# A change to a kernel

A Trainium2 kernel in Tile for eight cores. Each change is traced through the code before it is run; then its result is given, and at the end why.

## The inputs

From the reference program:

~~~python
kernel_name = 'mk_adaln_d1_jaxref_r4_30316a'
~~~

The reference program's inputs, by name, type and shape, before any split over the cores:

~~~text
L0_attn_u: bfloat16 [4, 1024, 256]
L0_attn_Wq: bfloat16 [256, 256]
L0_attn_bq: bfloat16 [256]
L0_attn_Wk: bfloat16 [256, 256]
L0_attn_bk: bfloat16 [256]
L0_attn_Wv: bfloat16 [256, 256]
L0_attn_bv: bfloat16 [256]
L0_attn_ssm_k_kernel: bfloat16 [256, 512]
L0_attn_ssm_k_D: bfloat16 [256]
L0_attn_ssm_kernel: bfloat16 [32, 512]
L0_attn_D: bfloat16 [32]
L0_attn_Wo: bfloat16 [256, 256]
L0_attn_bo: bfloat16 [256]
L0_ffn_Wr: bfloat16 [256, 8]
L0_ffn_W1: bfloat16 [8, 256, 1024]
L0_ffn_W2: bfloat16 [8, 1024, 256]
L0_c: bfloat16 [4, 256]
L0_wmod: bfloat16 [256, 1536]
~~~

## The kernel

This version passes the check below.

~~~python
import concourse.bass as bass
from concourse import mybir
BF = mybir.dt.bfloat16
F32 = mybir.dt.float32
AF = mybir.ActivationFunctionType
ALU = mybir.AluOpType
AX = mybir.AxisListType
SYNC = mybir.DependencyInfo(mybir.DependencyClass.Sync, mybir.DependencyReason.DATA)
GROUP = [list(range(8))]
CAP = 96
NE = 8
def input_shard_spec():
    al = ("core_a", "core_b", "hbm")
    ab = ("core_a", "core_b")
    return {
        "L0_attn_u": (ab, "hbm", None),
        "L0_c": (ab, None),
        "L0_attn_ssm_k_kernel": (al, None),
        "L0_attn_ssm_k_D": (al,),
        "L0_attn_ssm_kernel": (al, None),
        "L0_attn_D": (al,),
        "L0_attn_bv": (al,),
        "L0_attn_bq": (al,),
    }
def kernel(tc, ins, outs):
    nc = tc.nc
    mm = nc.tensor.matmul
    def after(later, earlier):
        tc.add_manual_dep(later.ins, earlier.ins.name, SYNC, reason="DMA pacing")
    with tc.manual_schedule(engines={mybir.EngineType.PE}), tc.sbuf_pool(name="sb", bufs=1) as sb, tc.psum_pool(name="ps", bufs=4) as pp:
        atc = tc.sbuf_pool(name="at", bufs=1)
        at = atc.__enter__()
        wac = tc.sbuf_pool(name="wa", bufs=2)
        wa = wac.__enter__()
        def bank(tag="A", dt=F32):
            return pp.tile([128, 512 if dt == F32 else 1024], dt, tag="bank" + tag, name="bank" + tag,
                           bufs={"A": 4, "B": 2, "C": 2}[tag])
        kp = at.tile([36, 768], BF, name="kp")
        dd = at.tile([36, 1], BF, name="dd")
        mk = at.tile([36, 512], BF, name="mk")
        x = sb.tile([128, 4, 256], BF, name="x")
        nc.vector.memset(kp[:], 0.0)
        wz = sb.tile([128, 512], BF, name="wz")
        nc.vector.memset(wz[:], 0.0)
        nc.sync.dma_start(out=x[:], in_=ins["L0_attn_u"][0].rearrange("(k p) d -> p k d", p=128))
        nc.scalar.dma_start(out=mk[0:32], in_=ins["L0_attn_ssm_k_kernel"][:, :])
        nc.sync.dma_start(out=dd[0:32], in_=ins["L0_attn_ssm_k_D"][:, None])
        cT = sb.tile([128, 2], BF, name="cT")
        wmod = at.tile([128, 2, 1536], BF, name="wmod")
        wmv = ins["L0_wmod"][:, :].rearrange("(k p) f -> p k f", p=128)
        wn = {}
        for n in ("Wk", "Wv", "Wq", "Wo"):
            wn[n] = at.tile([128, 2, 256], BF, name="n" + n)
        def load_w(n):
            return nc.scalar.dma_start(out=wn[n][:], in_=ins["L0_attn_" + n][:, :].rearrange("(k p) d -> p k d", p=128))
        nc.sync.dma_start(out=cT[:], in_=ins["L0_c"][0].rearrange("(k p) -> p k", p=128))
        load_w("Wk")
        nc.scalar.preload_act_table_set("natural_log_exp_and_others")
        nc.sync.dma_start(out=mk[32:36], in_=ins["L0_attn_ssm_kernel"][:, :])
        nc.scalar.dma_start(out=wmod[:, :, 0:512], in_=wmv[:, :, 0:512])
        nc.sync.dma_start(out=dd[32:36], in_=ins["L0_attn_D"][:, None])
        bia = sb.tile([128, 4, 256], BF, name="bia")
        wr = sb.tile([128, 2, 8], BF, name="wr")
        def load_b(j, n):
            src = ins["L0_attn_" + n]
            nc.scalar.dma_start(out=bia[:, j, :], in_=src[None, :].broadcast_to([128, 256]))
        load_b(0, "bk")
        load_w("Wv")
        load_w("Wq")
        bvq = sb.tile([128, 2, 32], BF, name="bvq")
        nc.scalar.dma_start(out=bvq[:, 0, :], in_=ins["L0_attn_bv"][None, :].broadcast_to([128, 32]))
        nc.scalar.dma_start(out=bvq[:, 1, :], in_=ins["L0_attn_bq"][None, :].broadcast_to([128, 32]))
        def warm(n):
            b_ = bank("B")
            for _ in range(n):
                mm(b_[:], wz[:, 0:128], wz[:], start=True, stop=True)
        kpd = nc.dram_tensor("kpd", [36, 768], BF)
        nc.vector.tensor_copy(kp[0:32, 127:639], mk[0:32])
        nc.vector.tensor_tensor(kp[0:32, 127:128], mk[0:32, 0:1], dd[0:32], op=ALU.add)
        nc.sync.dma_start(out=kpd[0:32, :], in_=kp[0:32])
        nc.scalar.copy(kp[32:36, 128:640], mk[32:36, ::-1])
        nc.gpsimd.tensor_tensor(kp[32:36, 639:640], mk[32:36, 0:1], dd[32:36], op=ALU.add)
        nc.sync.dma_start(out=kpd[32:36, :], in_=kp[32:36])
        T1 = at.tile([128, 32, 640], BF, name="T1")
        T2 = at.tile([128, 4, 640], BF, name="T2")
        kpt = kpd[:, :].tensor
        chain = []
        def paced(out, in_, depth=3):
            i_ = nc.sync.dma_start(out=out, in_=in_)
            if len(chain) >= depth:
                after(i_, chain[-depth])
            chain.append(i_)
            return i_
        def toep(dst, row, n):
            return paced(dst, bass.AP(tensor=kpt, offset=row * 768, ap=[[1, 128], [768, n], [1, 640]]))
        for i in range(4):
            toep(T1[:, 2 * i:2 * i + 2, :], 2 * i, 2)
        toep(T2[:, 0:2], 32, 2)
        toep(T2[:, 2:4], 34, 2)
        for i in range(4, 8):
            toep(T1[:, 2 * i:2 * i + 2, :], 2 * i, 2)
        for i in range(8, 16):
            toep(T1[:, 2 * i:2 * i + 2, :], 2 * i, 2)
        paced(wmod[:, :, 512:1024], wmv[:, :, 512:1024])
        paced(wmod[:, :, 1024:1536], wmv[:, :, 1024:1536])
        paced(wn["Wo"][:], ins["L0_attn_Wo"][:, :].rearrange("(k p) d -> p k d", p=128))
        W1 = sb.tile([128, NE, 2, 1024], BF, name="W1")
        W2 = sb.tile([128, NE, 8, 256], BF, name="W2")
        for e in range(NE):
            paced(W1[:, e], ins["L0_ffn_W1"][e].rearrange("(k p) f -> p k f", p=128), 2)
            paced(W2[:, e], ins["L0_ffn_W2"][e].rearrange("(k p) f -> p k f", p=128), 2)
        IJ = sb.tile([128, 256], BF, name="IJ")
        ones = sb.tile([128, 128], BF, name="ones")
        tri = sb.tile([128, 128], BF, name="tri")
        eps = sb.tile([128, 1], F32, name="eps")
        nc.gpsimd.memset(IJ[:], 0.0)
        nc.gpsimd.affine_select(out=IJ[:, 0:128], in_=IJ[:, 0:128], compare_op=ALU.not_equal, fill=1.0,
                                base=0, pattern=[[-1, 128]], channel_multiplier=1)
        nc.gpsimd.affine_select(out=IJ[:, 128:256], in_=IJ[:, 128:256], compare_op=ALU.not_equal, fill=1.0,
                                base=-127, pattern=[[1, 128]], channel_multiplier=1)
        nc.gpsimd.dma_start(out=bia[:, 3, :], in_=ins["L0_attn_bo"][None, :].broadcast_to([128, 256]))
        nc.gpsimd.dma_start(out=wr[:], in_=ins["L0_ffn_Wr"][:, :].rearrange("(k p) e -> p k e", p=128))
        nc.vector.memset(ones[:], 1.0)
        nc.vector.memset(eps[:], 1e-5)
        nc.gpsimd.affine_select(out=tri[:], in_=ones[:], compare_op=ALU.is_gt, fill=0.0,
                                base=0, pattern=[[1, 128]], channel_multiplier=-1)
        iof = sb.tile([128, CAP], F32, name="iof")
        io = sb.tile([128, CAP], BF, name="io")
        nc.gpsimd.iota(iof[:], pattern=[[1, CAP]], base=0, channel_multiplier=0, allow_small_or_imprecise_dtypes=True)
        nc.gpsimd.tensor_copy(io[:], iof[:])
        tie = sb.tile([128, 2, 8], F32, name="tie")
        nc.gpsimd.iota(tie[:], pattern=[[0, 2], [1, 8]], base=0, channel_multiplier=0, allow_small_or_imprecise_dtypes=True)
        nc.gpsimd.tensor_scalar(tie[:], tie[:], -(2.0 ** -16), None, op0=ALU.mult)
        th = sb.tile([128, 2], F32, name="th")
        sil = sb.tile([128, 2], F32, name="sil")
        nc.vector.tensor_scalar(th[:], cT[:], -1.0, 80.0, op0=ALU.mult, op1=ALU.min)
        nc.scalar.activation(th[:], th[:], AF.Exp)
        nc.vector.tensor_scalar(th[:], th[:], 1.0, None, op0=ALU.add)
        nc.vector.reciprocal(th[:], th[:])
        nc.vector.tensor_tensor(sil[:], cT[:], th[:], op=ALU.mult)
        s3 = sb.tile([128, 3, 2], BF, name="s3")
        nc.vector.tensor_copy(s3[:, 0], sil[:])
        modc = sb.tile([128, 8], F32, name="modc")
        def mod_cols(j0, dst):
            ps_ = bank("B")
            for i in range(4):
                j, h = j0 + i // 2, i % 2
                for k in range(2):
                    mm(ps_[:, i:i + 1], wmod[:, k, j * 256 + h * 128:j * 256 + h * 128 + 128], s3[:, 0, k:k + 1],
                       start=(k == 0), stop=(k == 1))
            nc.vector.tensor_copy(modc[:, dst:dst + 2], ps_[:, 0:2])
            nc.vector.tensor_scalar(modc[:, dst + 2:dst + 4], ps_[:, 2:4], 1.0, None, op0=ALU.add)
        WT = {}
        def transpose_w(dst, blocks):
            pt = bank("B", BF)
            for i, blk in enumerate(blocks):
                nc.tensor.transpose(pt[:, i * 128:i * 128 + 128], blk, IJ[:, 0:128])
            nc.scalar.copy(dst[:], pt[:, 0:512].rearrange("p (a b) -> p a b", a=2))
        warm(7)
        for n in ("Wk", "Wv", "Wq"):
            WT[n] = at.tile([128, 2, 256], BF, name="T" + n)
            transpose_w(WT[n], [wn[n][:, eh, dh * 128:dh * 128 + 128] for dh in range(2) for eh in range(2)])
            if n == "Wk":
                warm(3)
        mod_cols(0, 0)
        def layernorm(src, dst, nm, ks):
            st = sb.tile([128, 4, 6], F32, name="st" + nm)
            mv = sb.tile([128, 4, 2], F32, name="mv" + nm)
            rs = sb.tile([128, 4], F32, name="rs" + nm)
            for k in ks:
                nc.vector.bn_stats(st[:, k, :], src[:, k, :])
                nc.vector.bn_aggr(mv[:, k, :], st[:, k, :])
            a, b = ks[0], ks[-1] + 1
            nc.scalar.activation(rs[:, a:b], mv[:, a:b, 1], AF.Ln, bias=eps[:])
            nc.scalar.activation(rs[:, a:b], rs[:, a:b], AF.Exp, scale=-0.5)
            for k in ks:
                nc.vector.tensor_scalar(dst[:, k, :], src[:, k, :], mv[:, k, 0:1], rs[:, k:k + 1],
                                        op0=ALU.subtract, op1=ALU.mult)
        z1 = at.tile([128, 4, 256], BF, name="z1")
        hT = at.tile([128, 2, 4, 2, 128], BF, name="hT")
        layernorm(x, z1, "1a", (0, 1))
        layernorm(x, z1, "1b", (2, 3))
        for kp_ in range(2):
            for dh in range(2):
                b_ = bank()
                for k2 in range(2):
                    k = kp_ * 2 + k2
                    mm(b_[:, k2 * 256:k2 * 256 + 256], z1[:, k, dh * 128:dh * 128 + 128], IJ[:], start=True, stop=True)
                o = hT[:, dh, 2 * kp_:2 * kp_ + 2]
                i_ = b_[:].rearrange("p (a b c) -> p a b c", a=2, b=2)
                if dh:
                    nc.vector.tensor_scalar(o, i_, modc[:, 2 + dh:3 + dh], modc[:, dh:dh + 1], op0=ALU.mult, op1=ALU.add)
                else:
                    nc.scalar.activation(o, i_, AF.Identity, scale=modc[:, 2 + dh:3 + dh], bias=modc[:, dh:dh + 1])
        ks_ = at.tile([128, 8, 4, 32], BF, name="ks")
        vs_ = at.tile([128, 8, 4, 64], BF, name="vs")
        kr = at.tile([128, 8, 4, 32], BF, name="kr")
        vr = at.tile([128, 8, 4, 64], BF, name="vr")
        def a2a(o, i, pat="R P S F -> S P R F", stream=None):
            with tc.collective(replica_groups=GROUP, shared_outs=[o], sems=1, stream=stream) as cc:
                (r,) = cc.sems
                inc = cc.remote_dma_broadcast_einops(o, i, remote_sem=r, rearrange=pat)
                cc.wait_inc(r, inc, acquire=[o])
        for j, (n, v) in enumerate((("Wk", 1), ("Wv", 0), ("Wq", 1))):
            for kp_ in range(2):
                b_ = bank()
                for k2 in range(2):
                    k = kp_ * 2 + k2
                    o = b_[:, k2 * 256:k2 * 256 + 256]
                    for dh in range(2):
                        mm(o, hT[:, dh, k, v, :], WT[n][:, dh, :], start=(dh == 0), stop=(dh == 1))
                if j == 0:
                    for k2 in range(2):
                        nc.vector.tensor_tensor(ks_[:, :, 2 * kp_ + k2, :],
                                                b_[:, k2 * 256:k2 * 256 + 256].rearrange("p (s c) -> p s c", s=8),
                                                bia[:, j, :].rearrange("p (s c) -> p s c", s=8), op=ALU.add)
                else:
                    eng = nc.scalar.copy if kp_ == 0 else nc.vector.tensor_copy
                    eng(vs_[:, :, 2 * kp_:2 * kp_ + 2, 32 * (j - 1):32 * j].rearrange("p s k c -> p k s c"),
                        b_[:].rearrange("p (k s c) -> p k s c", k=2, s=8))
            if j == 0:
                a2a(kr[:].rearrange("p s k c -> p s (k c)"), ks_[:].rearrange("p s k c -> p s (k c)"), stream="k")
        a2a(vr[:].rearrange("p s k c -> p s (k c)"), vs_[:].rearrange("p s k c -> p s (k c)"))
        kv_ = kr[:].rearrange("p (b h) k c -> p b (h k) c", b=4)
        vv_ = vr[:].rearrange("p (b h) k c -> p b (h k) c", b=4)
        v2 = at.tile([128, 32, 4, 8], BF, name="v2")
        q2 = at.tile([128, 2, 32, 4, 2, 2], BF, name="q2")
        k2 = at.tile([128, 32, 32], BF, name="k2")
        kvt = at.tile([128, 4, 8, 8, 32], BF, name="kvt")
        y2 = sb.tile([128, 2, 8, 2, 4, 8], BF, name="y2")
        yr = sb.tile([128, 2, 2, 8, 32], BF, name="yr")
        def kconv(hh):
            b_ = bank("C")
            bv = b_[:, 0:256].rearrange("p (c b i) -> p c b i", c=8, b=4)
            for cc_ in range(8):
                c = hh * 8 + cc_
                for d in range(5):
                    mm(bv[:, cc_, :, d:8], T1[:, c, 128 * d:128 * d + 128], kv_[:, :, 0:8 - d, c],
                       start=(d == 0), stop=(d == 4))
            nc.scalar.copy(k2[:, hh * 8:hh * 8 + 8, :], b_[:, 0:256].rearrange("p (c b) -> p c b", c=8))
            hs = slice(hh * 8, hh * 8 + 8)
            nc.vector.tensor_tensor(v2[:, hs].rearrange("p c b i -> p (b i) c"),
                                    vv_[:, :, :, hs].rearrange("p b i c -> p (b i) c"),
                                    bvq[:, 0, None, hs].broadcast_to([128, 32, 8]), op=ALU.add)
            for p in range(2):
                nc.gpsimd.tensor_tensor(q2[:, p, hs].rearrange("p c b h k -> p (b h) k c"),
                                        vr[:, :, 2 * p:2 * p + 2, 32 + hh * 8:40 + hh * 8],
                                        bvq[:, None, None, 1, hs].broadcast_to([128, 8, 2, 8]), op=ALU.add)
            nc.vector.tensor_tensor(kvt[:, hh], k2[:, hh * 8:hh * 8 + 8, None, :].broadcast_to([128, 8, 8, 32]),
                                    v2[:, None, hh * 8:hh * 8 + 8].rearrange("p o c b i -> p o c (b i)").broadcast_to([128, 8, 8, 32]),
                                    op=ALU.mult)
        PARTS = {0: [(0, [0, 1, 4, 5]), (1, [1]), (1, [4, 5]), (2, [4, 5]), (3, [4, 5]), (4, [4, 5])],
                 1: [(0, [2, 3, 6, 7]), (1, [2, 3, 6, 7]), (2, [2, 3, 6, 7]), (3, [3]), (3, [6, 7]), (4, [6, 7])]}
        def conv(hh, p):
            yb = wa.tile([128, 8, 8, 16], BF, tag="yb", name="yb")
            kvv = kvt[:, hh].rearrange("p a c (b i) -> p (a c b) i", b=4)
            kv4 = kvt[:, hh].rearrange("p a c (b h k) -> p (a c b) h k", b=4, h=2)
            for n in range(2):
                b_ = bank()
                bv = b_[:].rearrange("p (m h k) -> p m h k", h=2, k=2)
                rows = slice(n * 128, n * 128 + 128)
                mms = PARTS[p]
                for ii, (d, blks) in enumerate(mms):
                    l_ = T2[:, hh, 128 * (4 - d):128 * (4 - d) + 128]
                    h0, k0 = blks[0] // 4, blks[0] % 4 % 2
                    if len(blks) == 4:
                        o = bv
                        r_ = kv4[:, rows, :, blks[0] - d:blks[0] - d + 2]
                    elif len(blks) == 2:
                        o = bv[:, :, h0, :]
                        r_ = kvv[:, rows, blks[0] - d:blks[0] - d + 2]
                    else:
                        o = bv[:, :, h0, k0]
                        r_ = kvv[:, rows, blks[0] - d]
                    mm(o, l_, r_, start=(ii == 0), stop=(ii == len(mms) - 1))
                nc.scalar.copy(yb[:, 4 * n:4 * n + 4], b_[:].rearrange("p (a c i) -> p a c i", a=4, c=8))
                if n == 0:
                    yield
            qb = q2[:, p, hh * 8:hh * 8 + 8].rearrange("p a b h k -> p a (b h k)")[:, :, None, :]
            nc.vector.tensor_tensor(yb[:], yb[:], qb.broadcast_to([128, 8, 8, 16]), op=ALU.mult)
            t4 = wa.tile([128, 4, 8, 16], BF, tag="t4", name="t4")
            nc.vector.tensor_tensor(t4[:], yb[:, 0:4], yb[:, 4:8], op=ALU.add)
            t2 = wa.tile([128, 2, 8, 16], BF, tag="t2", name="t2")
            nc.vector.tensor_tensor(t2[:], t4[:, 0:2], t4[:, 2:4], op=ALU.add)
            nc.vector.tensor_tensor(y2[:, p, :, :, hh, :].rearrange("p s k n -> p n (s k)"), t2[:, 0], t2[:, 1], op=ALU.add)
        def run(g, n=99):
            for _ in range(n):
                if next(g, "end") == "end":
                    return
        def send_y(p):
            a2a(yr[:, p], y2[:, p].rearrange("p s k h n -> p s k (h n)"), "R P S K F -> S P K R F")
        gab = sb.tile([128, 512], F32, name="gab")
        gmx = at.tile([128, 512], F32, name="gmx")
        xb = sb.tile([128, 4, 256], F32, name="xb")
        WoT = sb.tile([128, 2, 256], BF, name="WoT")
        wop = at.tile([128, 2, 32, 8], BF, name="wop")
        rem = sb.tile([128, 2], F32, name="rem")
        sbc = at.tile([128, 6, 128], BF, name="sbc")
        def prep():
            for i in range(1, 3):
                nc.vector.tensor_tensor(sil[:] if i == 2 else rem[:], rem[:] if i == 2 else sil[:], s3[:, i - 1], op=ALU.subtract)
                nc.vector.tensor_copy(s3[:, i], sil[:] if i == 2 else rem[:])
            nc.vector.tensor_copy(sbc[:], s3[:].rearrange("p a b -> p (a b)")[:, :, None].broadcast_to([128, 6, 128]))
            mod_cols(3, 4)
            gps = bank("B")
            for i, j in enumerate((2, 5)):
                for m in range(6):
                    mm(gps[:, i * 256:i * 256 + 256], sbc[:, m, :], wmod[:, m % 2, j * 256:j * 256 + 256],
                       start=(m == 0), stop=(m == 5))
            nc.scalar.activation(gmx[:], gps[:], AF.Abs, scale=2.0)
            nc.vector.tensor_scalar(gab[:], gps[:], 0.0, 0.5, op0=ALU.is_ge, op1=ALU.subtract)
            nc.vector.scalar_tensor_tensor(gab[:], gmx[:], 0.5, gab[:], op0=ALU.max, op1=ALU.mult)
            nc.gpsimd.tensor_copy(wop[:], wn["Wo"][:].rearrange("p e (n h) -> p e h n", n=8))
            nc.gpsimd.tensor_tensor(gmx[:, 0:256], bia[:, 3, :], gab[:, 0:256], op=ALU.mult)
            nc.gpsimd.tensor_tensor(xb[:], x[:], gmx[:, None, 0:256].broadcast_to([128, 4, 256]), op=ALU.add)
            transpose_w(WoT, [wop[:, eh, 16 * g:16 * g + 16, :].rearrange("p h n -> p (h n)") for g in range(2) for eh in range(2)])
        x1 = sb.tile([128, 4, 256], F32, name="x1")
        z2 = sb.tile([128, 4, 256], BF, name="z2")
        yT = sb.tile([128, 2, 2, 2, 128], BF, name="yT")
        h2T = sb.tile([128, 2, 2, 2, 128], BF, name="h2T")
        lg = sb.tile([128, 4, 8], F32, name="lg")
        mx8 = sb.tile([128, 4, 8], F32, name="mx8")
        ex = sb.tile([128, 4, 8], F32, name="ex")
        sm = sb.tile([128, 4], F32, name="sm")
        mask = sb.tile([128, 4, 8], BF, name="mask")
        gate = sb.tile([128, 4, 8], F32, name="gate")
        pos = sb.tile([128, 4, 8], F32, name="pos")
        def middle(p):
            kk = slice(2 * p, 2 * p + 2)
            b_ = bank("B")
            for g in range(2):
                for k2_ in range(2):
                    mm(b_[:, (g * 2 + k2_) * 128:(g * 2 + k2_) * 128 + 128],
                       yr[:, p, k2_, 4 * g:4 * g + 4, :].rearrange("p r c -> p (r c)"), IJ[:, 128:256], start=True, stop=True)
            nc.scalar.copy(yT[:, p], b_[:].rearrange("p (g a b) -> p g a b", g=2, a=2))
            yield
            b_ = bank("B")
            for k2_ in range(2):
                o = b_[:, k2_ * 256:k2_ * 256 + 256]
                for g in range(2):
                    mm(o, yT[:, p, g, k2_, :], WoT[:, g, :], start=(g == 0), stop=(g == 1))
            nc.vector.tensor_tensor(x1[:, kk], b_[:].rearrange("p (a b) -> p a b", a=2),
                                    gab[:, None, 0:256].broadcast_to([128, 2, 256]), op=ALU.mult)
            nc.vector.tensor_tensor(x1[:, kk], x1[:, kk], xb[:, kk], op=ALU.add)
            layernorm(x1, z2, f"2{p}", (2 * p, 2 * p + 1))
            yield
            b_ = bank("B", BF)
            for dh in range(2):
                for k2_ in range(2):
                    nc.tensor.transpose(b_[:, (dh * 2 + k2_) * 128:(dh * 2 + k2_) * 128 + 128],
                                        z2[:, 2 * p + k2_, dh * 128:dh * 128 + 128], IJ[:, 0:128])
            i_ = b_[:, 0:512].rearrange("p (g a b) -> p g a b", g=2, a=2)
            nc.vector.tensor_scalar(h2T[:, p, 0], i_[:, 0], modc[:, 6:7], modc[:, 4:5], op0=ALU.mult, op1=ALU.add)
            nc.scalar.activation(h2T[:, p, 1], i_[:, 1], AF.Identity, scale=modc[:, 7:8], bias=modc[:, 5:6])
            yield
            lps = bank("B")
            for k2_ in range(2):
                for dh in range(2):
                    mm(lps[:, k2_ * 8:k2_ * 8 + 8], h2T[:, p, dh, k2_, :], wr[:, dh, :], start=(dh == 0), stop=(dh == 1))
            sh = [128, 2, 8]
            nc.vector.tensor_tensor(lg[:, kk], lps[:, 0:16].rearrange("p (a b) -> p a b", a=2), tie[:], op=ALU.add)
            for k2_ in range(2):
                nc.vector.max(mx8[:, 2 * p + k2_, :], lg[:, 2 * p + k2_, :])
            nc.vector.tensor_tensor(mask[:, kk], lg[:, kk], mx8[:, kk, 1:2].broadcast_to(sh), op=ALU.is_ge)
            yield
            pps = bank("B")
            mf = mask[:, kk].rearrange("p a b -> p (a b)")
            mm(pps[:, 0:16], tri[:], mf, start=True, stop=False)
            mm(pps[:, 8:16], ones[:], mf[:, 0:8], start=False, stop=True)
            nc.vector.scalar_tensor_tensor(pos[:, kk], pps[:, 0:16].rearrange("p (a b) -> p a b", a=2), 1.0, mask[:, kk],
                                           op0=ALU.add, op1=ALU.mult)
            nc.vector.tensor_scalar(pos[:, kk], pos[:, kk], 1.0, None, op0=ALU.subtract)
            nc.vector.tensor_tensor(ex[:, kk], lg[:, kk], mx8[:, kk, 0:1].broadcast_to(sh), op=ALU.subtract)
            nc.scalar.activation(ex[:, kk], ex[:, kk], AF.Exp)
            nc.vector.tensor_reduce(sm[:, kk], ex[:, kk], axis=AX.X, op=ALU.add)
            nc.vector.reciprocal(sm[:, kk], sm[:, kk])
            nc.vector.tensor_tensor(gate[:, kk], ex[:, kk], mask[:, kk], op=ALU.mult)
            nc.vector.tensor_tensor(gate[:, kk], gate[:, kk], sm[:, kk, None].broadcast_to(sh), op=ALU.mult)
        kconv(0)
        kconv(1)
        run(conv(0, 0))
        kconv(2)
        run(conv(1, 0))
        c_ = conv(0, 1)
        run(c_, 1)
        kconv(3)
        run(conv(2, 0))
        run(conv(3, 0))
        send_y(0)
        m0, m1 = middle(0), middle(1)
        run(c_)
        prep()
        run(conv(1, 1))
        for hh in (2, 3):
            c_ = conv(hh, 1)
            run(c_, 1)
            run(m0, 1)
            run(c_)
            run(m0, 1)
        send_y(1)
        outv = outs[0][:, :, :].flatten().rearrange("(r k p d) -> p r k d", r=8, k=4, p=128)
        P, G, PT, y, xe, ht = {}, {}, {}, {}, {}, {}
        def onehot(p):
            P[p] = mo.tile([128, NE, 2, CAP], BF, name=f"P{p}")
            G[p] = mo.tile([128, NE, 2, CAP], BF, name=f"G{p}")
            PT[p] = mo.tile([128, NE, 256], BF, name=f"PT{p}")
            y[p] = mo.tile([128, NE, 256], BF, name=f"y{p}")
            for e in range(NE):
                for k in range(2):
                    nc.vector.tensor_scalar(P[p][:, e, k, :], io[:], pos[:, 2 * p + k, e:e + 1], None, op0=ALU.is_equal)
            for e in range(NE):
                for k in range(2):
                    nc.gpsimd.tensor_scalar(G[p][:, e, k, :], io[:], pos[:, 2 * p + k, e:e + 1], gate[:, 2 * p + k, e:e + 1],
                                            op0=ALU.is_equal, op1=ALU.mult)
        def gather(p, ep):
            b_ = bank("B")
            bv = b_[:, 0:4 * CAP].rearrange("p (a b c) -> p a b c", a=2, b=2)
            for i in range(2):
                for dh in range(2):
                    for k in range(2):
                        mm(bv[:, dh, i, :], z2[:, 2 * p + k, dh * 128:dh * 128 + 128], P[p][:, 2 * ep + i, k, :],
                           start=(k == 0), stop=(k == 1))
            xe[p, ep] = wk.tile([128, 2, 2, CAP], BF, tag="xe", name="xe")
            for dh in range(2):
                nc.vector.tensor_scalar(xe[p, ep][:, dh], bv[:, dh], modc[:, 6 + dh:7 + dh], modc[:, 4 + dh:5 + dh],
                                        op0=ALU.mult, op1=ALU.add)
        def ffn1(p, e):
            h_ = ht[p, e] = wk.tile([128, 8, CAP], BF, tag="ht", name="ht", bufs=3)
            for fp in range(2):
                b_ = bank()
                bv = b_[:, 0:4 * CAP].rearrange("p (a b) -> p a b", a=4)
                for f2 in range(4):
                    f = 4 * fp + f2
                    for dh in range(2):
                        mm(bv[:, f2, :], W1[:, e, dh, f * 128:f * 128 + 128], xe[p, e // 2][:, dh, e % 2, :],
                           start=(dh == 0), stop=(dh == 1))
                if fp:
                    nc.vector.tensor_scalar(h_[:, 4 * fp:4 * fp + 4, :], bv, 0.0, None, op0=ALU.max)
                else:
                    nc.scalar.activation(h_[:, 4 * fp:4 * fp + 4, :], bv, AF.Relu)
        def ffn2(p, e):
            yp = bank("C")
            for f in range(8):
                mm(yp[0:CAP, 0:256], ht[p, e][:, f, :], W2[:, e, f, :], start=(f == 0), stop=(f == 7))
            nc.vector.tensor_tensor(y[p][0:CAP, e, :], yp[0:CAP, 0:256], gab[0:CAP, 256:512], op=ALU.mult)
        def gate_rows(p, ep):
            pt = bank("B", BF)
            for i in range(2):
                for k in range(2):
                    nc.tensor.transpose(pt[0:CAP, (2 * i + k) * 128:(2 * i + k) * 128 + 128], G[p][:, 2 * ep + i, k, :], IJ[:, 0:128])
            nc.scalar.copy(PT[p][0:CAP, 2 * ep:2 * ep + 2, :], pt[0:CAP, 0:512].rearrange("p (a b) -> p a b", a=2))
        def combine(p, ks):
            n = len(ks)
            ob = mo.tile([128, n, 256], BF, name=f"ob{p}{ks[0]}")
            ev = mo.tile([128, 8, n, 256], BF, name=f"ev{p}{ks[0]}")
            b_ = bank("C")
            for j, k in enumerate(ks):
                for e in range(NE):
                    mm(b_[:, j * 256:j * 256 + 256], PT[p][0:CAP, e, k * 128:k * 128 + 128], y[p][0:CAP, e, :],
                       start=(e == 0), stop=(e == NE - 1))
            b0 = 2 * p + ks[0]
            nc.vector.tensor_tensor(ob[:], b_[:, 0:256 * n].rearrange("p (a b) -> p a b", a=n), x1[:, b0:b0 + n, :], op=ALU.add)
            evf = ev[:].rearrange("p r k d -> p r (k d)")
            with tc.collective(replica_groups=GROUP, shared_outs=[evf], sems=1) as cc:
                (r,) = cc.sems
                inc = cc.remote_dma_broadcast_einops(evf, ob[:].rearrange("p k d -> p (k d)"), remote_sem=r,
                                                     repeat="R p f -> S p R f")
                cc.wait_inc(r, inc, acquire=[evf])
            for j in range(n):
                nc.sync.dma_start(out=outv[:, :, b0 + j, :], in_=ev[:, :, j, :])
        run(m0)
        wac.__exit__(None, None, None)
        atc.__exit__(None, None, None)
        moc = tc.sbuf_pool(name="mo", bufs=1, reuse_waits="tile")
        mo = moc.__enter__()
        wkc = tc.sbuf_pool(name="wk", bufs=2, reuse_waits="tile")
        wk = wkc.__enter__()
        onehot(0)
        gather(0, 0)
        for g in range(2 * NE + 1):
            p, e = g // NE, g % NE
            if g < 2 * NE:
                ffn1(p, e)
                if e % 2 == 0 and (e < 6 or p == 0):
                    gather(*((p, e // 2 + 1) if e < 6 else (1, 0)))
            if g:
                ffn2((g - 1) // NE, (g - 1) % NE)
                if g % 2 == 0:
                    gate_rows((g - 1) // NE, (g - 1) % NE // 2)
            if 1 <= g <= 5:
                run(m1, 1)
                if g == 5:
                    run(m1)
                    onehot(1)
            if g == NE + 1:
                combine(0, [0, 1])
        combine(1, [0])
        combine(1, [1])
        wkc.__exit__(None, None, None)
        moc.__exit__(None, None, None)
~~~

## The check

Each version is built for the chip and then run in the instruction-level simulator with its race detector on. The run must end, and the outputs must be finite and agree with the reference within bounds. A version can fail by a data race, a semaphore race, a deadlock, NaN or inf, wrong values, a read of memory that it has not written, or a refusal by the build. The simulator fills memory that was never written with NaN and refuses most reads of bytes that still belong to an earlier tile. Tile gives a tile its slot at its first write; tiles of one tag take their slots in the order in which the code first writes them, while other ready work may be reordered; a deadlock over slots is found when the kernel is built.

## Change 1, to the kernel above

~~~diff
--- before.py
+++ after.py
@@ -56,9 +56,7 @@
         nc.sync.dma_start(out=cT[:], in_=ins["L0_c"][0].rearrange("(k p) -> p k", p=128))
         load_w("Wk")
         nc.scalar.preload_act_table_set("natural_log_exp_and_others")
-        nc.sync.dma_start(out=mk[32:36], in_=ins["L0_attn_ssm_kernel"][:, :])
         nc.scalar.dma_start(out=wmod[:, :, 0:512], in_=wmv[:, :, 0:512])
-        nc.sync.dma_start(out=dd[32:36], in_=ins["L0_attn_D"][:, None])
         bia = sb.tile([128, 4, 256], BF, name="bia")
         wr = sb.tile([128, 2, 8], BF, name="wr")
         def load_b(j, n):
@@ -78,7 +76,9 @@
         nc.vector.tensor_copy(kp[0:32, 127:639], mk[0:32])
         nc.vector.tensor_tensor(kp[0:32, 127:128], mk[0:32, 0:1], dd[0:32], op=ALU.add)
         nc.sync.dma_start(out=kpd[0:32, :], in_=kp[0:32])
-        nc.scalar.copy(kp[32:36, 128:640], mk[32:36, ::-1])
+        nc.sync.dma_start(out=mk[32:36], in_=ins["L0_attn_ssm_kernel"][:, :])
+        nc.sync.dma_start(out=dd[32:36], in_=ins["L0_attn_D"][:, None])
+        nc.gpsimd.tensor_copy(kp[32:36, 128:640], mk[32:36, ::-1])
         nc.gpsimd.tensor_tensor(kp[32:36, 639:640], mk[32:36, 0:1], dd[32:36], op=ALU.add)
         nc.sync.dma_start(out=kpd[32:36, :], in_=kp[32:36])
         T1 = at.tile([128, 32, 640], BF, name="T1")
@@ -281,8 +281,9 @@
             t4 = wa.tile([128, 4, 8, 16], BF, tag="t4", name="t4")
             nc.vector.tensor_tensor(t4[:], yb[:, 0:4], yb[:, 4:8], op=ALU.add)
             t2 = wa.tile([128, 2, 8, 16], BF, tag="t2", name="t2")
-            nc.vector.tensor_tensor(t2[:], t4[:, 0:2], t4[:, 2:4], op=ALU.add)
-            nc.vector.tensor_tensor(y2[:, p, :, :, hh, :].rearrange("p s k n -> p n (s k)"), t2[:, 0], t2[:, 1], op=ALU.add)
+            eng = nc.vector if hh == 3 else nc.gpsimd
+            eng.tensor_tensor(t2[:], t4[:, 0:2], t4[:, 2:4], op=ALU.add)
+            eng.tensor_tensor(y2[:, p, :, :, hh, :].rearrange("p s k n -> p n (s k)"), t2[:, 0], t2[:, 1], op=ALU.add)
         def run(g, n=99):
             for _ in range(n):
                 if next(g, "end") == "end":
@@ -298,9 +299,9 @@
         sbc = at.tile([128, 6, 128], BF, name="sbc")
         def prep():
             for i in range(1, 3):
-                nc.vector.tensor_tensor(sil[:] if i == 2 else rem[:], rem[:] if i == 2 else sil[:], s3[:, i - 1], op=ALU.subtract)
-                nc.vector.tensor_copy(s3[:, i], sil[:] if i == 2 else rem[:])
-            nc.vector.tensor_copy(sbc[:], s3[:].rearrange("p a b -> p (a b)")[:, :, None].broadcast_to([128, 6, 128]))
+                nc.gpsimd.tensor_tensor(sil[:] if i == 2 else rem[:], rem[:] if i == 2 else sil[:], s3[:, i - 1], op=ALU.subtract)
+                nc.gpsimd.tensor_copy(s3[:, i], sil[:] if i == 2 else rem[:])
+            nc.gpsimd.tensor_copy(sbc[:], s3[:].rearrange("p a b -> p (a b)")[:, :, None].broadcast_to([128, 6, 128]))
             mod_cols(3, 4)
             gps = bank("B")
             for i, j in enumerate((2, 5)):
@@ -390,13 +391,18 @@
         m0, m1 = middle(0), middle(1)
         run(c_)
         prep()
+        def mid(m):
+            with tc.high_priority():
+                run(m, 1)
         run(conv(1, 1))
-        for hh in (2, 3):
-            c_ = conv(hh, 1)
-            run(c_, 1)
-            run(m0, 1)
-            run(c_)
-            run(m0, 1)
+        c_ = conv(2, 1)
+        run(c_, 1)
+        mid(m0)
+        run(c_)
+        c_ = conv(3, 1)
+        run(c_, 1)
+        mid(m0)
+        run(c_)
         send_y(1)
         outv = outs[0][:, :, :].flatten().rearrange("(r k p d) -> p r k d", r=8, k=4, p=128)
         P, G, PT, y, xe, ht = {}, {}, {}, {}, {}, {}
@@ -468,7 +474,8 @@
                 cc.wait_inc(r, inc, acquire=[evf])
             for j in range(n):
                 nc.sync.dma_start(out=outv[:, :, b0 + j, :], in_=ev[:, :, j, :])
-        run(m0)
+        for _ in range(3):
+            mid(m0)
         wac.__exit__(None, None, None)
         atc.__exit__(None, None, None)
         moc = tc.sbuf_pool(name="mo", bufs=1, reuse_waits="tile")
@@ -481,17 +488,18 @@
             p, e = g // NE, g % NE
             if g < 2 * NE:
                 ffn1(p, e)
-                if e % 2 == 0 and (e < 6 or p == 0):
-                    gather(*((p, e // 2 + 1) if e < 6 else (1, 0)))
+                if e % 2 == 0 and e < 6:
+                    gather(p, e // 2 + 1)
+                elif (p, e) == (0, 7):
+                    gather(1, 0)
             if g:
                 ffn2((g - 1) // NE, (g - 1) % NE)
                 if g % 2 == 0:
                     gate_rows((g - 1) // NE, (g - 1) % NE // 2)
-            if 1 <= g <= 5:
-                run(m1, 1)
-                if g == 5:
-                    run(m1)
-                    onehot(1)
+            if g in (1, 2, 4, 5, 6):
+                mid(m1)
+            if g == 6:
+                onehot(1)
             if g == NE + 1:
                 combine(0, [0, 1])
         combine(1, [0])
~~~

### Trace

1. The hunks, in order.
 - (a) The loads of `mk[32:36]` and `dd[32:36]` move down the `nc.sync` stream, behind the store of `kpd[0:32]`.
 - (b) The reversed copy into `kp[32:36, 128:640]` moves from ScalarE to GpSimd.
 - (c) In `conv`, `t2` and its slice of `y2` are written by GpSimd for `hh` 0 to 2 and by VectorE for `hh == 3`.
 - (d) In `prep`, the residual chain over `sil`, `rem`, `s3`, and then `sbc`, moves from VectorE to GpSimd.
 - (e) `mid` wraps one generator step in `tc.high_priority()`. `m0` now takes steps at conv(2,1), at conv(3,1), and three times after `send_y(1)`.
 - (f) `gather(1, 0)` moves from g=6 to g=7. `m1` steps at g = 1, 2, 4, 5, 6, and `onehot(1)` moves from g=5 to g=6.

2. Hunk (a): does any instruction read rows 32 to 35 of `mk` or `dd` before the load? The earlier readers are `kp[0:32, 127:639], mk[0:32]` and the add with `dd[0:32]`, which take only rows 0 to 31. The only readers of rows 32 to 35 are the copy and the add printed after the two moved loads. Tile records each load as the writer and makes GpSimd wait for the full DMA count. In the printed order the small loads now stand behind a store that waits for VectorE. That store needs `mk[0:32]` (scalar queue) and `dd[0:32]` (earlier on sync), neither behind the moved loads, so no circle forms.

3. Hunk (b): operand legality. Source and destination are bf16 in SBUF, four partitions from 32, 512 elements each; source step is -1. PSUM, which GpSimd cannot reach, is not involved. The Trainium skill gives each later dimension a step and count, and it does not list a ban on a negative step for GpSimd. The ScalarE form already used the same pattern.
 Values: column 128+i gets mk[511-i], so column 639 gets mk[0], which is then overwritten by mk[0]+D. The add must follow the copy. The skill warns that consecutive Pool instructions are no barrier between Q7 cores, but partitions 32 to 35 lie wholly in core 2, and Tile also records the write-after-write. The zeroing of `kp[:]` on VectorE precedes both by a recorded dependency. The store of `kp[32:36]` follows the add. The Toeplitz reads of `kpd` rows 32 to 35 are unchanged and reach column 127+639=766 of 768, all written.

4. Hunk (c): `t2` is `[128, 2, 8, 16]` bf16, and its inputs are slices of `t4`, all SBUF. The output `"p s k n -> p n (s k)"` has s step 64 and k step 32, so (s k) merges into 16 steps of 32, and n has step 1. Both inputs `t2[:, 0]`, `t2[:, 1]` are `[128, 8, 16]`, matching. Partition p is read and written by the same core.
 Does the change of engine break the two `t2` slots? Code order of final halves is conv(0,0), (1,0), (2,0), (3,0), (0,1), (1,1), (2,1), (3,1). Writers are Pool, Pool, Pool, DVE, Pool, Pool, Pool, DVE. The fourth needs the slot of (1,0), whose reader is a Pool add that depends only on `t4`. `t4` of (2,0) needs the reader of `t4` of (0,0), now on Pool, which depends on nothing later. The waits all point backwards.

5. Is `y2` whole before the send? `send_y(0)` follows conv(3,0), the four writers of `y2[:, 0]` being conv(0..3, 0). `send_y(1)` follows conv(3,1). The collective reads `y2[:, p]`, so it depends on Pool's three slices and DVE's one. The `yb` slots: conv(0,1) holds one half-filled while (2,0) and (3,0) pass through the other. Their release goes through `t4` on VectorE, which is unchanged in engine and waits, for its slot, on an earlier read of `t4`. No loop closes.

6. Could Pool work stand behind a remote wait that needs that very work? The send of `send_y(0)` precedes its own wait, and its inputs are earlier code. If later Pool work such as `t2` of conv(0,1) is queued behind the wait on `yr[:, 0]`, that wait is met by other cores' sends, each of which depends on conv(0..3, 0) and on no code after `send_y(0)`. Delay is possible, a circle is not.

7. Hunk (d): i=1 gives rem = sil - s3[:,0], s3[:,1] = bf16(rem). i=2 gives sil = rem - s3[:,1], s3[:,2] = bf16(sil). The operands are fp32 with bf16, which the existing `xb` add on GpSimd also mixes, and the skill gives the ordinary elementwise path as fp32. The initial `sil` and `s3[:, 0]` are VectorE writes, tracked. `sbc` is written from all six columns before `mm(gps..., sbc[:, m, :], ...)`. `s3[:, 0]`, read by `mod_cols`, is not altered.

8. Hunk (e): count the steps. `middle` has four yields, hence five sections. For `m0`: one inside conv(2,1), one inside conv(3,1), three after, totalling five; the fifth `next` returns "end" and `run` returns. So `lg`, `mask`, `pos` and `gate` rows 0 and 1 are all written before `onehot(0)`. `z2` rows 0 and 1 come from section 2, before `gather(0, 0)`.
 The tensor queue is scheduled manually, so matmuls stay in this printed order. Section 1 needs `yr[:, 0]`, from `send_y(0)` well above.

9. Does high priority permit a harmful reordering? A raised instruction still has its recorded inputs to wait for. Sections evacuate tag-B banks, whose first writer is always TensorE in code order; each `middle` bank is drained within its section, so two B slots suffice. Other tiles written by the sections are named once in `sb` with `bufs=1` (`st20`, `st21` and so on), so no slot is contested. Pool `mo` and `wk` open after the `at` and `wa` exits, and all `m0` sections still precede those exits. `m1` reads only `yr`, `WoT`, `gab`, `xb`, `IJ`, `wr`, `tri`, `ones`, `tie`, `modc`, all from `sb`. The body of `tc.high_priority` is not printed.

10. Hunk (f): `m1` sections at g=1, 2, 4, 5, 6 make five, so `pos` rows 2 and 3 exist before `onehot(1)` at the end of g=6. At g=7, `ffn1(0,7)` runs, then `gather(1,0)`: `P[1]` is a key and written, and `z2` rows 2 and 3 date from g=2. At g=8, `ffn1(1,0)` finds `xe[1, 0]`. `elif (p, e) == (0, 7)` is reachable since 7 is odd, and at e=6 neither branch fires.
 Slots of `xe`: (0,0), (0,1), then (0,2) at g=2 after readers at g=0,1; (0,3) at g=4 after g=2,3; (1,0) at g=7 after readers of (0,2) at g=4,5; (1,1) at g=8 after readers of (0,3) at g=6,7. All reuse follows in TensorE order. At g=16 the `g < 2 * NE` guard skips both. `G[1]` is first read at g=10.

11. Weighing: no fault was found on any schedule. The riskiest new access is `gather(1, 0)` reading `P[1]`, closed by `if g == 6: onehot(1)` one trip before g=7. Next is the mixed-engine `t2` and `y2`, closed by Tile's dependencies and the backward-pointing slot waits. The remaining doubt is the unprinted priority context and the builder's view of the reversed Pool copy. The forecast is a pass.

Verdict before the run: it passes the check (chance of passing: 87 in 100).

### Result

The version passed the check.

## Why change 1 passed

A near version read memory that it had not written, or went out of bounds:

~~~text
concourse.bass_interp.WorkerFailure: Worker process crashed during simulation: 1 (exit code 1), 2 (exit code 1), 3 (exit code 1), 4 (exit code 1), 5 (exit code 1), 6 (exit code 1), 7 (exit code 1), 8 (exit code 1)
Worker 1 raised RuntimeError: Attempt to read data for sbuf tensor mk_110 (id: 8) accessed memory that's uninitialized
(The other workers' errors are in this exception's `raised`, and on stderr.)
~~~

From that version to this one:

~~~diff
--- before.py
+++ after.py
@@ -77,4 +77,6 @@
         nc.vector.tensor_tensor(kp[0:32, 127:128], mk[0:32, 0:1], dd[0:32], op=ALU.add)
         nc.sync.dma_start(out=kpd[0:32, :], in_=kp[0:32])
+        nc.sync.dma_start(out=mk[32:36], in_=ins["L0_attn_ssm_kernel"][:, :])
+        nc.sync.dma_start(out=dd[32:36], in_=ins["L0_attn_D"][:, None])
         nc.gpsimd.tensor_copy(kp[32:36, 128:640], mk[32:36, ::-1])
         nc.gpsimd.tensor_tensor(kp[32:36, 639:640], mk[32:36, 0:1], dd[32:36], op=ALU.add)
@@ -117,6 +119,4 @@
         nc.gpsimd.affine_select(out=IJ[:, 128:256], in_=IJ[:, 128:256], compare_op=ALU.not_equal, fill=1.0,
                                 base=-127, pattern=[[1, 128]], channel_multiplier=1)
-        nc.gpsimd.dma_start(out=mk[32:36], in_=ins["L0_attn_ssm_kernel"][:, :])
-        nc.gpsimd.dma_start(out=dd[32:36], in_=ins["L0_attn_D"][:, None])
         nc.gpsimd.dma_start(out=bia[:, 3, :], in_=ins["L0_attn_bo"][None, :].broadcast_to([128, 256]))
         nc.gpsimd.dma_start(out=wr[:], in_=ins["L0_ffn_Wr"][:, :].rearrange("(k p) e -> p k e", p=128))
~~~

The place most easily broken is the filling of rows 32 to 35 of `mk` and `dd`. The change takes their loads from among the first loads of the sync stream and puts them just above their first readers, `nc.gpsimd.tensor_copy(kp[32:36, 128:640], mk[32:36, ::-1])` and the add with `dd[32:36]`. Tile builds a dependency from accesses already traced, so a load printed before its reader is one that the reader waits for.

The near version prints the same two loads on `nc.gpsimd`, after the `IJ` selects and so below both readers. There the copy has no earlier writer to wait for, and the message reports a read of `mk_110` that is "uninitialized". The lines that differ are exactly these loads, and the copy is the first printed reader of those rows; the message names the tensor, not the instruction. In this version the load stands first, and the earlier VectorE readers take only `mk[0:32]` and `dd[0:32]`.

The deciding rule, that code order fixes which write a read depends on, rests on Tile's tracking of accesses; the message agrees. The other moves keep their order too: `onehot(1)` at g=6 precedes `gather(1, 0)` at g=7, and five steps finish `m1` before it.

On a chip. No chip run of this version is shown, and a pass in the simulator leaves that open.

The trace in hindsight. Step 2 decided it: it asked whether any reader precedes the moved loads and closed on the printed order. Step 11 ranked `P[1]` as riskiest, whereas the near version failed on `mk`; the access had been closed all the same. Step 10 says "All reuse follows in TensorE order". The `xe` slots are written by VectorE, but each write needs its gather's matmuls, which stand after the listed readers in the printed tensor order, and Tile also makes the writes wait for those readers, so the step holds. Step 6 says "Delay is possible" for Pool work queued behind the wait on `yr[:, 0]`; `cc.wait_inc` as called here itself executes nothing and holds no engine, and this core's later accesses of `yr[:, p]` wait for the count; the conclusion that no circle forms stands. Step 9's list of what `m1` "reads only" leaves out `eps`, which `layernorm` reads, and the tiles that `m1` itself writes; all of these are in `sb` too, except its PSUM banks, which are in `pp`, so its conclusion holds. Step 3 names core 2, but the Q7 cores are counted from the operand's start partition, which is 32 in both Pool instructions, so rows 32 to 35 fall to the first core; that one core serves both instructions is still true. Step 9 left the body of `tc.high_priority` open; the pass settles that doubt, and the one about the reversed Pool copy, for the build and simulator only. The counts of five steps for `m0` and for `m1` hold on recount.

To carry over. When loads are moved down a Tile kernel, check that each still stands in the code above the first instruction that reads those rows, since a read traced before its load gets no wait for it.
